# A change to a kernel

A Trainium2 kernel in raw Bass. Each change is traced through the code before it is run; then its result is given, and at the end why.

## The inputs

From the reference program:

~~~python
kernel_name = 'mk_prb_d1_jaxref_r8_0e0523'
~~~

The reference program's inputs, by name, type and shape:

~~~text
L0_attn_x: float32 [32, 256, 128]
L0_attn_Wq: float32 [128, 128]
L0_attn_bq: float32 [128]
L0_attn_Wk: float32 [128, 128]
L0_attn_bk: float32 [128]
L0_attn_Wv: float32 [128, 128]
L0_attn_bv: float32 [128]
L0_attn_Wl: float32 [128, 128]
L0_attn_bl: float32 [128]
L0_attn_Wo: float32 [128, 128]
L0_attn_bo: float32 [128]
L0_ffn_gate_w: float32 [128, 8]
L0_ffn_gate_b: float32 [8]
L0_ffn_w1: float32 [8, 128, 512]
L0_ffn_b1: float32 [8, 512]
L0_ffn_w2: float32 [8, 512, 128]
L0_ffn_b2: float32 [8, 128]
L0_ffn_ln_g: float32 [128]
L0_ffn_ln_b: float32 [128]
~~~

## The kernel

This version passes the check below.

~~~python
from contextlib import ExitStack
import numpy as np
import concourse.bass as bass
from concourse import mybir
from concourse.alu_op_type import AluOpType as ALU
F32 = mybir.dt.float32
F32R = mybir.dt.float32r
ACT = mybir.ActivationFunctionType
AX = mybir.AxisListType
P = 128
D = 128
SEQ = 256
BLK = 512
T = BLK // P
H = 16
HD = D // H
PL = H // 4
E = 8
FF = 512
FC = FF // P
NCH = E * FC
EPS = 1e-5
TEMP = 0.9
SCALE = 1.0 / float(np.sqrt(HD))
RING = 10
HRING = 4
LAG = 8
PSLOTS = 2
UNITS = H
MAX0 = 10
NORM_AT = 5
WO_AT = 8
MT_AT = 28
STAGE = 6
DOWN_AT = (-1, -1, -1, 0, 1, 2, 3, 4)
GT_AT = 1
ACCT_AT = 6
XT_AT = 8
QK_AT = 11
UP0_AT = 13
def build(nc, x, wq, bq, wk, bk, wv, bv, wl, wlp, bl, blp, wo, bo, gate_w, gate_b, w1, b1t, w2, b2t,
          ln_g, ln_b, out):
    NB = x.shape[0] * x.shape[1] // BLK
    x_blk = x.rearrange("(b s) (p u) d -> b p s (u d)", s=2, u=2)
    out_blk = out.rearrange("(b s) (p u) d -> b p s (u d)", s=2, u=2)
    with ExitStack() as ctx:
        def sb(name, shape, dt=F32):
            return ctx.enter_context(nc.sbuf_tensor(name, shape, dt))
        def ps(name, shape):
            return ctx.enter_context(nc.psum_tensor(name, shape, F32))
        def sem(name):
            return ctx.enter_context(nc.semaphore(name))
        q_dram = nc.dram_tensor("q_dram", [4, 32, PL, BLK], F32).ap()
        k_dram = nc.dram_tensor("k_dram", [4, 32, PL, BLK], F32).ap()
        m_dram = nc.dram_tensor("m_dram", [4, PL, BLK], F32).ap()
        g_dram = nc.dram_tensor("g_dram", [E, BLK], F32).ap()
        o_dram = nc.dram_tensor("o_dram", [4, 32, PL, BLK], F32).ap()
        w1_hi, w1_lo = sb("w1_hi", [P, NCH, P], F32R), sb("w1_lo", [P, NCH, P], F32R)
        w2_hi, w2_lo = sb("w2_hi", [P, NCH, P], F32R), sb("w2_lo", [P, NCH, P], F32R)
        wq_hi, wq_lo = sb("wq_hi", [P, D], F32R), sb("wq_lo", [P, D], F32R)
        wk_hi, wk_lo = sb("wk_hi", [P, D], F32R), sb("wk_lo", [P, D], F32R)
        wv_hi, wv_lo = sb("wv_hi", [P, D], F32R), sb("wv_lo", [P, D], F32R)
        gw_hi, gw_lo = sb("gw_hi", [P, E], F32R), sb("gw_lo", [P, E], F32R)
        wo_sb = sb("wo_sb", [P, D])
        cols = sb("cols", [P, 4])
        bv_col = sb("bv_col", [P, 1])
        b1_sb = sb("b1_sb", [P, NCH])
        b2_sb = sb("b2_sb", [P, E])
        gb_bc = sb("gb_bc", [P, E])
        v_bias = sb("v_bias", [P, D])
        res_bias = sb("res_bias", [P, D])
        lng_bc = sb("lng_bc", [P, D])
        ident = sb("ident", [P, P])
        gw_raw = sb("gw_raw", [P, E])
        before = sb("before", [P, E, E])
        pause = sb("pause", [P, 1])
        half = sb("half", [P, T])
        x_sb = sb("x_sb", [P, T, D])
        stats, mv, vare, rstd = sb("stats", [P, T, 6]), sb("mv", [P, T, 2]), sb("vare", [P, T]), sb("rstd", [P, T])
        xn = sb("xn", [P, T, D])
        xT_next = sb("xT_next", [P, 2, BLK], F32R)
        xT = sb("xT", [P, 2, BLK], F32R)
        Qs, Ks = sb("Qs", [P, PL, BLK], F32R), sb("Ks", [P, PL, BLK], F32R)
        V1 = sb("V1", [P, T, H, 2 * HD])
        mx = sb("mx", [P, T, H])
        mT = sb("mT", [H, BLK], F32R)
        prob = sb("prob", [P, PSLOTS, 2, BLK])
        o_sb = sb("o_sb", [P, PL, BLK])
        num, den = sb("num", [P, BLK]), sb("den", [P, BLK])
        xres, base = sb("xres", [P, T, D]), sb("base", [P, T, D])
        z, gexp, gate = sb("z", [P, T, E]), sb("gexp", [P, T, E]), sb("gate", [P, T, E])
        keep, gmax, gsum = sb("keep", [P, T, E]), sb("gmax", [P, T]), sb("gsum", [P, T])
        cmp_a, cmp_b = sb("cmp_a", [P, T, E, E]), sb("cmp_b", [P, T, E, E])
        gT = sb("gT", [E, BLK])
        G = sb("G", [P, E, BLK])
        h = sb("h", [P, HRING, BLK])
        h_hi, h_lo = sb("h_hi", [P, RING, BLK], F32R), sb("h_lo", [P, RING, BLK], F32R)
        q_hl, k_hl = h_hi[:, STAGE:STAGE + 2, :], h_hi[:, STAGE + 2:STAGE + 4, :]
        y_g, accT = sb("y_g", [P, BLK]), sb("accT", [P, BLK])
        stats2, mv2, vare2, rstd2 = sb("stats2", [P, T, 6]), sb("mv2", [P, T, 2]), sb("vare2", [P, T]), sb("rstd2", [P, T])
        fin = sb("fin", [P, T, D])
        up_ps = ps("up_ps", [P, 2, BLK])
        y_ps = ps("y_ps", [P, 2, BLK])
        s_ps = ps("s_ps", [P, 2, 2, BLK])
        a_ps, b_ps = y_ps[:, 0, :], y_ps[:, 1, :]
        mT_ps = s_ps[0:H, 0, 0, :]
        w_in = sem("w_in")
        stage_in = [sem("stage_in0"), sem("stage_in1")]
        stage_used = sem("stage_used")
        small_ready = sem("small_ready")
        const_ready = sem("const_ready")
        dve_const = sem("dve_const")
        w_hi_done = sem("w_hi_done")
        setup_pe = sem("setup_pe")
        x_in = sem("x_in")
        ln1_step = sem("ln1_step")
        rstd_ready = sem("rstd_ready")
        xn_ready = sem("xn_ready")
        xres_ready = sem("xres_ready")
        xT_ps_ready = sem("xT_ps_ready")
        xT_step = sem("xT_step")
        qkvg_ps = sem("qkvg_ps")
        strips_set = sem("strips_set")
        strips_stored = sem("strips_stored")
        qk_split = sem("qk_split")
        v_ready = sem("v_ready")
        z_step = sem("z_step")
        keep_step = sem("keep_step")
        qk_stored = sem("qk_stored")
        qk_loaded = sem("qk_loaded")
        scores_ready = sem("scores_ready")
        max_done = sem("max_done")
        mT_ps_ready = sem("mT_ps_ready")
        mT_ready = sem("mT_ready")
        m_stored = sem("m_stored")
        m_loaded = sem("m_loaded")
        exp_done = sem("exp_done")
        av_done = sem("av_done")
        o_out = sem("o_out")
        o_stored = sem("o_stored")
        o_loaded = sem("o_loaded")
        norm_step = sem("norm_step")
        wo_ps_ready = sem("wo_ps_ready")
        base_ready = sem("base_ready")
        gexp_ready = sem("gexp_ready")
        gate_step = sem("gate_step")
        gT_ps_ready = sem("gT_ps_ready")
        gT_ready = sem("gT_ready")
        g_stored = sem("g_stored")
        g_loaded = sem("g_loaded")
        xT_moved = sem("xT_moved")
        up_done = sem("up_done")
        gelu_done = sem("gelu_done")
        lo_done = sem("lo_done")
        down_done = sem("down_done")
        acc_step = sem("acc_step")
        accT_ps_ready = sem("accT_ps_ready")
        ln2_step = sem("ln2_step")
        rstd2_ready = sem("rstd2_ready")
        fin_step = sem("fin_step")
        out_done = sem("out_done")
        W_SMALL = 16 * 18
        LN1, LN2, ZST, KEEP, GST, NORM = 3, 4, 3, 6, 4, 2
        ACC = 2 * E
        def unit(n):
            return n // 4, n % 2 * 2, n // 2 % 2
        def has_max_unit(n):
            return MAX0 <= n < MAX0 + UNITS
        w1_v = w1.rearrange("e d f -> d e f")
        w2_v = w2.rearrange("e (c p) d -> p (e c) d", p=P)
        halves = [w1_v[:, 0:4, :], w1_v[:, 4:8, :], w2_v[:, 0:16, :], w2_v[:, 16:32, :]]
        block = ctx.enter_context(nc.Block())
        @block.sync
        def _(sp):
            for dst, src in ((cols[:, 0:1], bq), (cols[:, 1:2], bk), (cols[:, 2:3], blp), (bv_col[:, :], bv),
                             (xn[:, 0, :], wq), (xn[:, 1, :], wk), (xn[:, 2, :], wv), (xn[:, 3, :], wl),
                             (xres[:, 0, :], wlp), (wo_sb[:, :], wo), (gw_raw[:, :], gate_w), (b1_sb[:, :], b1t),
                             (b2_sb[:, :], b2t), (gb_bc[:, :], gate_b.partition_broadcast(P)),
                             (xres[:, 1, :], bl.partition_broadcast(P)), (res_bias[:, :], bo.partition_broadcast(P)),
                             (xres[:, 2, :], ln_b.partition_broadcast(P)), (lng_bc[:, :], ln_g.partition_broadcast(P))):
                sp.dma_start(dst, src).then_inc(w_in, 16)
            sp.dma_start(x_sb[:, :, :].rearrange("p (s u) d -> p s (u d)", s=2), x_blk[0]).then_inc(x_in, 16)
            for n in range(2):
                sp.dma_start(G[:, 4 * n:4 * n + 4, :], halves[n]).then_inc(stage_in[n], 16)
            def store_qk():
                for dram, t, src in ((q_dram, q_hl, (0, 0, 1)), (k_dram, k_hl, (0, 1, 0))):
                    for c in range(3):
                        sp.dma_start(dram[:, 8 * c:8 * c + 8, :, :].rearrange("j r g n -> (r g) j n"),
                                     t[:, src[c], :].bitcast(F32)).then_inc(qk_stored, 16)
            def load_qk():
                sp.dma_start(Qs[:, :, :].bitcast(F32), q_dram.rearrange("j r g n -> (j r) g n")).then_inc(qk_loaded, 16)
                sp.dma_start(Ks[:, :, :].bitcast(F32), k_dram.rearrange("j r g n -> (j r) g n")).then_inc(qk_loaded, 16)
            def block_moves(b, x_next, first=False, last=False):
                s = (lambda v: v) if isinstance(b, int) else sp.snap
                w_split, w_qks, w_max = s(b * 4 + 8), s(b * 96 + 192), s(b + 1)
                w_16, w_scores = s(b * 16 + 16), s(b * 2 * UNITS + 2 * UNITS)
                w_olast = s(b * 4 + 4)
                w_acc, w_up, w_xt = s(b * ACC), s(b * NCH), s(b * 2 + 2)
                sp.wait_ge(mT_ready, w_max)
                sp.dma_start(m_dram.rearrange("j g n -> (j g) n"), mT[:, :].bitcast(F32)).then_inc(m_stored, 16)
                sp.wait_ge(m_stored, w_16)
                sp.dma_start(Qs[24:P:32, :, :].bitcast(F32), m_dram).then_inc(m_loaded, 16)
                sp.wait_ge(xn_ready, w_max)
                sp.wait_ge(xres_ready, w_max)
                sp.dma_start(x_sb[:, :, :].rearrange("p (s u) d -> p s (u d)", s=2), x_next).then_inc(x_in, 16)
                if not first:
                    sp.wait_ge(up_done, w_up)
                else:
                    sp.wait_ge(xT_step, w_xt)
                sp.dma_start(xT[:, :, :].bitcast(F32), xT_next[:, :, :].bitcast(F32)).then_inc(xT_moved, 16)
                sp.wait_ge(gT_ready, w_max)
                sp.dma_start(g_dram, gT[:, :]).then_inc(g_stored, 16)
                sp.wait_ge(g_stored, w_16)
                if not first:
                    sp.wait_ge(acc_step, w_acc)
                sp.dma_start(G[:, :, :], g_dram.partition_broadcast(P)).then_inc(g_loaded, 16)
                if not last:
                    sp.wait_ge(qk_split, w_split)
                    store_qk()
                sp.wait_ge(o_out, w_olast)
                sp.dma_start(o_dram.rearrange("j r g n -> (j r) g n"), o_sb[:, :, :]).then_inc(o_stored, 16)
                sp.wait_ge(o_stored, w_16)
                sp.dma_start(num[:, :], o_dram[:, 0:8, :, :].rearrange("j r g n -> (r g) j n")).then_inc(o_loaded, 16)
                sp.dma_start(den[:, :], o_dram[:, 8:16, :, :].rearrange("j r g n -> (r g) j n")).then_inc(o_loaded, 16)
                if not last:
                    sp.wait_ge(qk_stored, w_qks)
                    sp.wait_ge(scores_ready, w_scores)
                    load_qk()
            sp.wait_ge(strips_set, 1)
            sp.dma_start(q_dram.rearrange("j r g n -> (j r) g n"), Ks[:, :, :].bitcast(F32)).then_inc(strips_stored, 16)
            sp.dma_start(k_dram.rearrange("j r g n -> (j r) g n"), Ks[:, :, :].bitcast(F32)).then_inc(strips_stored, 16)
            sp.wait_ge(strips_stored, 32)
            sp.wait_ge(qk_split, 4)
            store_qk()
            sp.wait_ge(qk_stored, 96)
            load_qk()
            block_moves(0, x_blk[1], first=True)
            with sp.Fori(0, NB - 2) as i:
                block_moves(i + 1, x_blk[2:NB][i])
            block_moves(NB - 1, x_blk[NB - 1], last=True)
        @block.gpsimd
        def _(pool):
            nc.gpsimd.memset(ident[:, :], 0.0)
            nc.gpsimd.memset(before[:, :, :], 1.0)
            nc.gpsimd.memset(half[:, :], -0.5).then_inc(const_ready, 1)
            pool.wait_ge(const_ready, 1)
            nc.gpsimd.affine_select(out=ident[:, :], in_=ident[:, :], compare_op=ALU.not_equal, fill=1.0,
                                    base=0, pattern=[[-1, P]], channel_multiplier=1).then_inc(const_ready, 1)
            nc.gpsimd.affine_select(out=before[:, :, :], in_=before[:, :, :], compare_op=ALU.is_gt, fill=0.0,
                                    base=0, pattern=[[1, E], [-1, E]], channel_multiplier=0).then_inc(const_ready, 1)
            pool.wait_ge(const_ready, 3)
            def rstd_of(b):
                pool.wait_ge(ln1_step, b * LN1 + 3)
                nc.gpsimd.tensor_tensor(rstd[:, :], vare[:, :], half[:, :], ALU.pow).then_inc(rstd_ready, 1)
            def residual(b, first):
                if not first:
                    pool.wait_ge(base_ready, b)
                pool.wait_ge(x_in, b * 16 + 16)
                nc.gpsimd.tensor_tensor(xres[:, :, :], x_sb[:, :, :], res_bias[:, :].unsqueeze(1).broadcast_to((P, T, D)),
                                        ALU.add).then_inc(xres_ready, 1)
            def low_part(b, n):
                pool.wait_ge(gelu_done, b * 2 * NCH + 2 * n + 2)
                if n >= RING:
                    pool.wait_ge(down_done, b * NCH + n - RING + 1)
                nc.gpsimd.tensor_tensor(h_lo[:, n % RING, :], h[:, n % HRING, :], h_hi[:, n % RING, :].bitcast(F32),
                                        ALU.subtract).then_inc(lo_done, 1)
            def rstd2_of(b):
                pool.wait_ge(ln2_step, b * LN2 + 3)
                nc.gpsimd.tensor_tensor(rstd2[:, :], vare2[:, :], half[:, :], ALU.pow).then_inc(rstd2_ready, 1)
            def result(b):
                pool.wait_ge(ln2_step, b * LN2 + 4)
                nc.gpsimd.tensor_tensor(fin[:, :, :], fin[:, :, :], lng_bc[:, :].unsqueeze(1).broadcast_to((P, T, D)),
                                        ALU.mult).then_inc(fin_step, 1)
                pool.wait_ge(fin_step, b * 2 + 1)
                nc.gpsimd.tensor_tensor(fin[:, :, :], fin[:, :, :], base[:, :, :], ALU.add).then_inc(fin_step, 1)
            pool.sem_inc(out_done, 16)
            pool.wait_ge(small_ready, 1)
            rstd_of(0)
            residual(0, True)
            rstd_of(1)
            with pool.Fori(0, NB - 1) as i:
                for n in range(NCH):
                    low_part(i, n)
                    if n == WO_AT + 1:
                        residual(i + 1, False)
                rstd_of(i + 2)
                rstd2_of(i)
                result(i)
            for n in range(NCH):
                low_part(NB - 1, n)
            rstd2_of(NB - 1)
            result(NB - 1)
        @block.scalar
        def _(act):
            act.wait_ge(small_ready, 1)
            def gate_exp(b):
                act.wait_ge(z_step, b * ZST + 2)
                nc.scalar.activation(gexp[:, :, :], z[:, :, :], ACT.Exp, scale=1.0 / TEMP).then_inc(gexp_ready, 1)
            def softmax_exp(b, n):
                act.wait_ge(scores_ready, b * 2 * UNITS + UNITS + n + 1)
                if n >= PSLOTS:
                    act.wait_ge(av_done, b * UNITS + n - PSLOTS + 1)
                nc.scalar.activation(prob[:, n % PSLOTS], s_ps[:, n % 2], ACT.Exp, scale=SCALE).then_inc(exp_done, 1)
            def gelu(b, n, stage_free):
                act.wait_ge(up_done, b * NCH + n + 1)
                if n >= HRING:
                    act.wait_ge(lo_done, b * NCH + n - HRING + 1)
                nc.scalar.activation(h[:, n % HRING, :], up_ps[:, n % 2, :], ACT.Gelu, bias=b1_sb[:, n:n + 1]).then_inc(gelu_done, 1)
                if n == STAGE:
                    act.wait_ge(*stage_free)
                if n >= RING:
                    act.wait_ge(down_done, b * NCH + n - RING + 1)
                nc.scalar.activation(h_hi[:, n % RING, :], up_ps[:, n % 2, :], ACT.Gelu, bias=b1_sb[:, n:n + 1]).then_inc(gelu_done, 1)
            def softmax_phase(b):
                gate_exp(b)
                for n in range(UNITS):
                    softmax_exp(b, n)
            def store_out(b):
                act.wait_ge(fin_step, b * 2 + 2)
                act.dma_start(out_blk[b], fin[:, :, :].rearrange("p (s u) d -> p s (u d)", s=2)).then_inc(out_done, 16)
            for n in range(2):
                act.wait_ge(stage_used, n + 1)
                act.dma_start(G[:, 4 * n:4 * n + 4, :].rearrange("p a (b c) -> p (a b) c", c=P),
                              halves[2 + n]).then_inc(stage_in[n], 16)
            softmax_phase(0)
            with act.Fori(0, NB - 1) as i:
                for n in range(NCH):
                    gelu(i, n, (qk_stored, i * 96 + 192))
                softmax_phase(i + 1)
                store_out(i)
            for n in range(NCH):
                gelu(NB - 1, n, (qk_split, NB * 4 + 4))
            store_out(NB - 1)
            act.wait_ge(out_done, 16 * NB + 16)
        @block.vector
        def _(dve):
            def setup():
                count = [0]
                def step(ins):
                    count[0] += 1
                    ins.then_inc(dve_const, 1)
                def stepped():
                    dve.wait_ge(dve_const, count[0])
                nc.vector.memset(Ks[:, :, :].bitcast(F32), -1.0).then_inc(strips_set, 1)
                nc.vector.memset(up_ps[:, :, :], 0.0)
                step(nc.vector.memset(V1[:, :, :, HD:2 * HD], 1.0))
                dve.wait_ge(w_in, W_SMALL)
                step(nc.vector.tensor_copy(base[:, 0, :], bv_col[:, :].broadcast_to((P, D))))
                assert count[0] == 2
                nc.vector.tensor_copy(wq_hi[:, :], xn[:, 0, :])
                step(nc.vector.tensor_copy(gw_hi[:, :], gw_raw[:, :]))
                stepped()
                nc.vector.tensor_tensor(wq_lo[:, :], xn[:, 0, :], wq_hi[:, :].bitcast(F32), ALU.subtract)
                nc.vector.tensor_tensor(gw_lo[:, :], gw_raw[:, :], gw_hi[:, :].bitcast(F32), ALU.subtract)
                nc.vector.tensor_tensor(res_bias[:, :], res_bias[:, :], xres[:, 2, :], ALU.add)
                dve.wait_ge(setup_pe, 1)
                nc.vector.tensor_copy(base[:, 1:3, :], a_ps[:, 0:2 * D].rearrange("p (a b) -> p a b", a=2)).then_inc(dve_const, 1)
                count[0] += 1
                assert count[0] == 4
                dve.wait_ge(setup_pe, 2)
                nc.vector.tensor_copy(wk_hi[:, :], b_ps[:, 0:D])
                step(nc.vector.tensor_copy(wv_hi[:, :], b_ps[:, D:2 * D]))
                stepped()
                nc.vector.tensor_tensor(wk_lo[:, :], b_ps[:, 0:D], wk_hi[:, :].bitcast(F32), ALU.subtract)
                nc.vector.tensor_tensor(wv_lo[:, :], b_ps[:, D:2 * D], wv_hi[:, :].bitcast(F32), ALU.subtract)
                nc.vector.tensor_tensor(v_bias[:, :], b_ps[:, 2 * D:3 * D], xres[:, 1, :], ALU.add)
                nc.vector.tensor_tensor(cols[:, 3:4], b_ps[:, 3 * D:3 * D + 1], cols[:, 2:3], ALU.add).then_inc(small_ready, 1)
                dve.wait_ge(small_ready, 1)
            def split_w(n):
                stage = G[:, 4 * (n % 2):4 * (n % 2) + 4, :].rearrange("p a (b c) -> p (a b) c", c=P)
                hi, lo = ((w1_hi, w1_lo), (w2_hi, w2_lo))[n // 2]
                at = slice(16 * (n % 2), 16 * (n % 2) + 16)
                dve.wait_ge(stage_in[n % 2], 16 * (n // 2) + 16)
                nc.vector.tensor_copy(hi[:, at, :], stage).then_inc(w_hi_done, 1)
                dve.wait_ge(w_hi_done, n + 1)
                nc.vector.tensor_tensor(lo[:, at, :], stage, hi[:, at, :].bitcast(F32), ALU.subtract).then_inc(stage_used, 1)
            def norm_stats(b, src, st, agg, ve, steps, per):
                for t in range(T):
                    last = nc.vector.bn_stats(st[:, t, :], src(t))
                last.then_inc(steps, 1)
                dve.wait_ge(steps, b * per + 1)
                nc.vector.memset(pause[:, :], 0.0)
                for t in range(T):
                    last = nc.vector.bn_aggr(agg[:, t, :], st[:, t, :])
                last.then_inc(steps, 1)
                dve.wait_ge(steps, b * per + 2)
                nc.vector.tensor_scalar(ve[:, :], agg[:, :, 1], EPS, None, ALU.add).then_inc(steps, 1)
            def ln1_stats(b):
                dve.wait_ge(x_in, b * 16 + 16)
                norm_stats(b, lambda t: x_sb[:, t, :], stats, mv, vare, ln1_step, LN1)
            def ln1_apply(b):
                dve.wait_ge(rstd_ready, b + 1)
                for t in range(T):
                    last = nc.vector.tensor_scalar(xn[:, t, :], x_sb[:, t, :], mv[:, t, 0:1], rstd[:, t:t + 1],
                                                   ALU.subtract, ALU.mult)
                last.then_inc(xn_ready, 1)
            def take_xT(b, first):
                dve.wait_ge(xT_ps_ready, b + 1)
                if not first:
                    dve.wait_ge(xT_moved, b * 16)
                nc.vector.tensor_copy(xT_next[:, 0, :], b_ps).then_inc(xT_step, 1)
                dve.wait_ge(xT_step, b * 2 + 1)
                nc.vector.tensor_tensor(xT_next[:, 1, :], b_ps, xT_next[:, 0, :].bitcast(F32),
                                        ALU.subtract).then_inc(xT_step, 1)
            def split_qk(b):
                for m, (ps_, bias, hl) in enumerate(((a_ps, cols[:, 0:1], q_hl), (b_ps, cols[:, 3:4], k_hl))):
                    dve.wait_ge(qkvg_ps, b * 4 + m + 1)
                    nc.vector.tensor_scalar(hl[:, 0, :], ps_, bias, None, ALU.add).then_inc(qk_split, 1)
                    dve.wait_ge(qk_split, b * 4 + 2 * m + 1)
                    nc.vector.scalar_tensor_tensor(hl[:, 1, :], ps_, bias, hl[:, 0, :].bitcast(F32), ALU.add,
                                                   ALU.subtract).then_inc(qk_split, 1)
            def take_v(b, first):
                dve.wait_ge(qkvg_ps, b * 4 + 3)
                nc.vector.tensor_tensor(V1[:, :, :, 0:HD], a_ps.rearrange("p (t h d) -> p t h d", t=T, h=H),
                                        v_bias[:, :].rearrange("p (h d) -> p h d", h=H).unsqueeze(1).broadcast_to((P, T, H, HD)),
                                        ALU.add).then_inc(v_ready, 1)
            def take_logits(b):
                dve.wait_ge(qkvg_ps, b * 4 + 4)
                nc.vector.tensor_tensor(z[:, :, :], b_ps[:, 0:T * E].rearrange("p (t e) -> p t e", t=T),
                                        gb_bc[:, :].unsqueeze(1).broadcast_to((P, T, E)), ALU.add).then_inc(z_step, 1)
                dve.wait_ge(z_step, b * ZST + 1)
                nc.vector.tensor_reduce(gmax[:, :], z[:, :, :], axis=AX.X, op=ALU.max).then_inc(keep_step, 1)
                mine = z[:, :, :].unsqueeze(3).broadcast_to((P, T, E, E))
                other = z[:, :, :].unsqueeze(2).broadcast_to((P, T, E, E))
                nc.vector.tensor_tensor(cmp_a[:, :, :, :], other, mine, ALU.is_equal).then_inc(keep_step, 1)
                nc.vector.tensor_tensor(cmp_b[:, :, :, :], other, mine, ALU.is_gt).then_inc(keep_step, 1)
                dve.wait_ge(keep_step, b * KEEP + 2)
                nc.vector.tensor_tensor(cmp_a[:, :, :, :].rearrange("p t e f -> p t (e f)"),
                                        cmp_a[:, :, :, :].rearrange("p t e f -> p t (e f)"),
                                        before[:, :, :].rearrange("p e f -> p (e f)").unsqueeze(1).broadcast_to((P, T, E * E)),
                                        ALU.mult).then_inc(keep_step, 1)
                dve.wait_ge(keep_step, b * KEEP + 4)
                nc.vector.tensor_tensor(cmp_a[:, :, :, :], cmp_a[:, :, :, :], cmp_b[:, :, :, :], ALU.add).then_inc(keep_step, 1)
                dve.wait_ge(keep_step, b * KEEP + 5)
                nc.vector.tensor_reduce(keep[:, :, :], cmp_a[:, :, :, :], axis=AX.X, op=ALU.add).then_inc(keep_step, 1)
                nc.vector.tensor_tensor(z[:, :, :], z[:, :, :], gmax[:, :].unsqueeze(2).broadcast_to((P, T, E)),
                                        ALU.subtract).then_inc(z_step, 1)
                dve.wait_ge(keep_step, b * KEEP + 6)
                nc.vector.tensor_scalar(keep[:, :, :], keep[:, :, :], 1.5, None, ALU.is_lt).then_inc(z_step, 1)
            def take_max(b, n):
                g, j, s = unit(n)
                dve.wait_ge(scores_ready, b * 2 * UNITS + n + 1)
                heads = slice(4 * j + g, 4 * j + g + 5, 4)
                nc.vector.tensor_reduce(mx[:, 2 * s:2 * s + 2, heads].rearrange("p u j -> p j u"),
                                        s_ps[:, n % 2].rearrange("p j (u k) -> p j u k", u=2),
                                        axis=AX.X, op=ALU.max).then_inc(max_done, 1)
            def take_mT(b, first):
                dve.wait_ge(mT_ps_ready, b + 1)
                if not first:
                    dve.wait_ge(m_stored, b * 16)
                nc.vector.tensor_copy(mT[:, :], mT_ps).then_inc(mT_ready, 1)
            def gates(b):
                dve.wait_ge(gexp_ready, b + 1)
                nc.vector.tensor_tensor(gexp[:, :, :], gexp[:, :, :], keep[:, :, :], ALU.mult).then_inc(gate_step, 1)
                dve.wait_ge(gate_step, b * GST + 1)
                nc.vector.tensor_reduce(gsum[:, :], gexp[:, :, :], axis=AX.X, op=ALU.add).then_inc(gate_step, 1)
                dve.wait_ge(gate_step, b * GST + 2)
                nc.vector.reciprocal(gsum[:, :], gsum[:, :]).then_inc(gate_step, 1)
                dve.wait_ge(gate_step, b * GST + 3)
                nc.vector.tensor_tensor(gate[:, :, :], gexp[:, :, :], gsum[:, :].unsqueeze(2).broadcast_to((P, T, E)),
                                        ALU.mult).then_inc(gate_step, 1)
            def take_gT(b, first):
                dve.wait_ge(gT_ps_ready, b + 1)
                if not first:
                    dve.wait_ge(g_stored, b * 16)
                nc.vector.tensor_copy(gT[:, :], up_ps[0:E, 1, :]).then_inc(gT_ready, 1)
            def take_o(b, g, first):
                dve.wait_ge(av_done, b * UNITS + 4 * g + 4)
                if g == 0 and not first:
                    dve.wait_ge(o_stored, b * 16)
                nc.vector.tensor_copy(o_sb[:, g, :], up_ps[:, g % 2, :]).then_inc(o_out, 1)
            def attn_norm(b):
                dve.wait_ge(o_loaded, b * 32 + 32)
                nc.vector.reciprocal(den[:, :], den[:, :]).then_inc(norm_step, 1)
                dve.wait_ge(norm_step, b * NORM + 1)
                nc.vector.tensor_tensor(num[:, :], num[:, :], den[:, :], ALU.mult).then_inc(norm_step, 1)
            def attn_add(b):
                dve.wait_ge(wo_ps_ready, b + 1)
                dve.wait_ge(xres_ready, b + 1)
                dve.wait_ge(lo_done, b * NCH + 1)
                nc.vector.tensor_tensor(base[:, :, :], b_ps.rearrange("p (t d) -> p t d", t=T), xres[:, :, :],
                                        ALU.add).then_inc(base_ready, 1)
            def gate_y(b, e):
                if e == 0:
                    dve.wait_ge(g_loaded, b * 16 + 16)
                dve.wait_ge(down_done, b * NCH + FC * (e + 1))
                if e >= 2:
                    dve.wait_ge(acc_step, b * ACC + 2 * e - 1)
                dst = accT[:, :] if e == 0 else y_g[:, :]
                nc.vector.scalar_tensor_tensor(dst, y_ps[:, e % 2, :], b2_sb[:, e:e + 1], G[:, e, :], ALU.add, ALU.mult).then_inc(acc_step, 1)
            def add_y(b, e):
                if e == 0:
                    return
                dve.wait_ge(acc_step, b * ACC + 2 * e)
                nc.vector.tensor_tensor(accT[:, :], accT[:, :], y_g[:, :], ALU.add).then_inc(acc_step, 2 if e == E - 1 else 1)
            def ln2_stats(b):
                dve.wait_ge(accT_ps_ready, b + 1)
                norm_stats(b, lambda t: a_ps[:, t * D:(t + 1) * D], stats2, mv2, vare2, ln2_step, LN2)
            def ln2_apply(b):
                dve.wait_ge(rstd2_ready, b + 1)
                dve.wait_ge(out_done, b * 16 + 16)
                for t in range(T):
                    last = nc.vector.tensor_scalar(fin[:, t, :], a_ps[:, t * D:(t + 1) * D], mv2[:, t, 0:1],
                                                   rstd2[:, t:t + 1], ALU.subtract, ALU.mult)
                last.then_inc(ln2_step, 1)
            setup()
            ln1_stats(0)
            ln1_apply(0)
            take_xT(0, True)
            split_qk(0)
            take_v(0, True)
            take_logits(0)
            for n in range(4):
                split_w(n)
            for n in range(UNITS):
                take_max(0, n)
            take_mT(0, True)
            gates(0)
            take_gT(0, True)
            ln1_stats(1)
            ln1_apply(1)
            take_o(0, 0, True)
            take_o(0, 1, True)
            take_xT(1, False)
            take_o(0, 2, True)
            split_qk(1)
            take_o(0, 3, True)
            with dve.Fori(0, NB - 1) as i:
                for n in range(NCH):
                    if n == 1:
                        take_v(i + 1, False)
                        take_logits(i + 1)
                    if n == NORM_AT:
                        attn_norm(i)
                    if n == WO_AT:
                        attn_add(i)
                    if n > LAG and (n - LAG) % FC == 0:
                        gate_y(i, (n - LAG) // FC - 1)
                    if has_max_unit(n):
                        take_max(i + 1, n - MAX0)
                    if n > LAG and (n - LAG) % FC == 0:
                        add_y(i, (n - LAG) // FC - 1)
                    if n == MT_AT:
                        take_mT(i + 1, False)
                gate_y(i, E - 3)
                add_y(i, E - 3)
                gates(i + 1)
                gate_y(i, E - 2)
                add_y(i, E - 2)
                take_gT(i + 1, False)
                ln1_stats(i + 2)
                take_o(i + 1, 0, False)
                gate_y(i, E - 1)
                add_y(i, E - 1)
                ln1_apply(i + 2)
                ln2_stats(i)
                take_o(i + 1, 1, False)
                ln2_apply(i)
                take_xT(i + 2, False)
                take_o(i + 1, 2, False)
                split_qk(i + 2)
                take_o(i + 1, 3, False)
            last_b = NB - 1
            attn_norm(last_b)
            attn_add(last_b)
            for e in range(E):
                gate_y(last_b, e)
                add_y(last_b, e)
            ln2_stats(last_b)
            ln2_apply(last_b)
        @block.tensor
        def _(pe):
            def split_product(dst, w_hi, w_lo, m_hi, m_lo, first=True, last=True):
                nc.tensor.matmul(dst, w_hi, m_hi, start=first, stop=False)
                nc.tensor.matmul(dst, w_lo, m_hi, start=False, stop=False)
                return nc.tensor.matmul(dst, w_hi, m_lo, start=False, stop=last)
            def setup():
                pe.wait_ge(const_ready, 3)
                pe.wait_ge(w_in, W_SMALL)
                nc.tensor.transpose(a_ps[:, 0:D], xn[:, 1, :], ident[:, :])
                nc.tensor.transpose(a_ps[:, D:2 * D], xn[:, 2, :], ident[:, :]).then_inc(setup_pe, 1)
                pe.wait_ge(dve_const, 4)
                nc.tensor.matmul(b_ps[:, 0:D], base[:, 1, :], xres[:, 0, :], start=True, stop=True)
                nc.tensor.matmul(b_ps[:, D:2 * D], base[:, 2, :], xn[:, 3, :], start=True, stop=True)
                nc.tensor.matmul(b_ps[:, 2 * D:3 * D], base[:, 0, :], xn[:, 3, :], start=True, stop=True)
                nc.tensor.matmul(b_ps[:, 3 * D:3 * D + 1], xres[:, 0, :], cols[:, 1:2], start=True, stop=True).then_inc(setup_pe, 1)
                pe.wait_ge(small_ready, 1)
            def make_xT(b, b_ps_used=None):
                if b_ps_used is not None:
                    pe.wait_ge(*b_ps_used)
                pe.wait_ge(xn_ready, b + 1)
                for t in range(T):
                    last = nc.tensor.transpose(b_ps[:, t * P:(t + 1) * P], xn[:, t, :], ident[:, :])
                last.then_inc(xT_ps_ready, 1)
            def make_qk(b, a_ps_used=None):
                pe.wait_ge(xT_step, b * 2 + 2)
                if a_ps_used is not None:
                    pe.wait_ge(*a_ps_used)
                split_product(a_ps, wq_hi[:, :], wq_lo[:, :], xT_next[:, 0, :], xT_next[:, 1, :]).then_inc(qkvg_ps, 1)
                split_product(b_ps, wk_hi[:, :], wk_lo[:, :], xT_next[:, 0, :], xT_next[:, 1, :]).then_inc(qkvg_ps, 1)
            def make_v_logits(b):
                pe.wait_ge(qk_split, b * 4 + 2)
                for t in range(T):
                    tok = slice(t * P, (t + 1) * P)
                    last = split_product(a_ps[:, tok], xT_next[:, 0, tok], xT_next[:, 1, tok], wv_hi[:, :], wv_lo[:, :])
                last.then_inc(qkvg_ps, 1)
                pe.wait_ge(qk_split, b * 4 + 4)
                for t in range(T):
                    tok = slice(t * P, (t + 1) * P)
                    last = split_product(b_ps[:, t * E:(t + 1) * E], xT_next[:, 0, tok], xT_next[:, 1, tok], gw_hi[:, :], gw_lo[:, :])
                last.then_inc(qkvg_ps, 1)
            def max_scores(b, n):
                g, j, s = unit(n)
                if n == 0:
                    pe.wait_ge(qk_loaded, b * 32 + 32)
                if n >= 2:
                    pe.wait_ge(max_done, b * UNITS + n - 1)
                for u in range(2):
                    for d in range(2):
                        rows = slice(32 * (j + d), 32 * (j + d) + 24)
                        last = nc.tensor.matmul(s_ps[:, n % 2, d, u * SEQ:(u + 1) * SEQ],
                                                Qs[rows, g, s * SEQ + u * P:s * SEQ + (u + 1) * P],
                                                Ks[rows, g, s * SEQ:(s + 1) * SEQ], start=True, stop=True)
                last.then_inc(scores_ready, 1)
            def make_mT(b):
                pe.wait_ge(max_done, b * UNITS + UNITS)
                for t in range(T):
                    last = nc.tensor.transpose(mT_ps[:, t * P:(t + 1) * P], mx[:, t, :], ident[:, :])
                last.then_inc(mT_ps_ready, 1)
            def soft_scores(b, n):
                g, j, s = unit(n)
                if n == 0:
                    pe.wait_ge(m_loaded, b * 16 + 16)
                if n >= 2:
                    pe.wait_ge(exp_done, b * UNITS + n - 1)
                for u in range(2):
                    for d in range(2):
                        rows = slice(32 * (j + d), 32 * (j + d) + 25)
                        last = nc.tensor.matmul(s_ps[:, n % 2, d, u * SEQ:(u + 1) * SEQ],
                                                Ks[rows, g, s * SEQ + u * P:s * SEQ + (u + 1) * P],
                                                Qs[rows, g, s * SEQ:(s + 1) * SEQ], start=True, stop=True)
                last.then_inc(scores_ready, 1)
            def weigh(b, n):
                g, j, s = unit(n)
                if n == 4:
                    pe.wait_ge(gT_ready, b + 1)
                if n % 4 == 0 and g >= 2:
                    pe.wait_ge(o_out, b * PL + g - 1)
                pe.wait_ge(exp_done, b * UNITS + n + 1)
                for u in range(2):
                    for d in range(2):
                        rows = slice(32 * (j + d), 32 * (j + d) + 2 * HD)
                        last = nc.tensor.matmul(up_ps[rows, g % 2, s * SEQ:(s + 1) * SEQ], V1[:, 2 * s + u, 4 * (j + d) + g, :],
                                                prob[:, n % PSLOTS, d, u * SEQ:(u + 1) * SEQ], start=u == 0, stop=u == 1)
                last.then_inc(av_done, 1)
            def make_gT(b):
                pe.wait_ge(gate_step, b * GST + 4)
                for t in range(T):
                    last = nc.tensor.transpose(up_ps[0:E, 1, t * P:(t + 1) * P], gate[:, t, :], ident[:, :])
                last.then_inc(gT_ps_ready, 1)
            def attn_out(b, b_ps_used):
                pe.wait_ge(norm_step, b * NORM + 2)
                pe.wait_ge(*b_ps_used)
                for t in range(T):
                    last = nc.tensor.matmul(b_ps[:, t * D:(t + 1) * D], num[:, t * P:(t + 1) * P], wo_sb[:, :],
                                            start=True, stop=True)
                last.then_inc(wo_ps_ready, 1)
            def up(b, n):
                if n == 0:
                    pe.wait_ge(xT_moved, b * 16 + 16)
                if n < 2:
                    pe.wait_ge(o_out, b * PL + PL - 1 + n)
                else:
                    pe.wait_ge(gelu_done, b * 2 * NCH + 2 * n - 2)
                split_product(up_ps[:, n % 2, :], w1_hi[:, n, :], w1_lo[:, n, :], xT[:, 0, :], xT[:, 1, :]).then_inc(up_done, 1)
            def down(b, n, a_ps_used=None):
                e, c = n // FC, n % FC
                pe.wait_ge(lo_done, b * NCH + n + 1)
                if n == 0:
                    pe.wait_ge(*a_ps_used)
                if c == 0 and e == 1:
                    pe.wait_ge(base_ready, b + 1)
                if c == 0 and e >= 2:
                    pe.wait_ge(acc_step, b * ACC + max(1, 2 * (e - 2)))
                split_product(y_ps[:, e % 2, :], w2_hi[:, n, :], w2_lo[:, n, :], h_hi[:, n % RING, :], h_lo[:, n % RING, :],
                              first=c == 0, last=c == FC - 1).then_inc(down_done, 1)
            def make_accT(b):
                pe.wait_ge(acc_step, b * ACC + ACC)
                for t in range(T):
                    last = nc.tensor.transpose(a_ps[:, t * D:(t + 1) * D], accT[:, t * P:(t + 1) * P], ident[:, :])
                last.then_inc(accT_ps_ready, 1)
            def softmax_phase(b, former=None):
                def deferred(n):
                    for m, at in enumerate(DOWN_AT):
                        if at == n and former is not None:
                            down(former, NCH - LAG + m)
                deferred(-1)
                soft_scores(b, 0)
                soft_scores(b, 1)
                for n in range(UNITS):
                    if n + 2 < UNITS:
                        soft_scores(b, n + 2)
                    weigh(b, n)
                    if n == GT_AT:
                        make_gT(b)
                    deferred(n)
                    if former is not None and n == ACCT_AT:
                        make_accT(former)
                    if n == XT_AT:
                        make_xT(b + 1, (z_step, 1) if former is None else None)
                    if n == QK_AT:
                        make_qk(b + 1, (v_ready, 1) if former is None else (ln2_step, former * LN2 + LN2))
                    if n == UP0_AT:
                        if former is None:
                            pe.wait_ge(stage_used, 4)
                        up(b, 0)
            setup()
            make_xT(0)
            make_qk(0)
            make_v_logits(0)
            for n in range(UNITS):
                max_scores(0, n)
            make_mT(0)
            softmax_phase(0)
            with pe.Fori(0, NB - 1) as i:
                for n in range(NCH):
                    if n > 0:
                        up(i, n)
                    if n == 1:
                        make_v_logits(i + 1)
                    if has_max_unit(n):
                        max_scores(i + 1, n - MAX0)
                    if n >= LAG:
                        down(i, n - LAG, (v_ready, i + 2))
                    if n == WO_AT:
                        attn_out(i, (z_step, i * ZST + ZST + 1))
                    if n == MT_AT:
                        make_mT(i + 1)
                softmax_phase(i + 1, i)
            for n in range(NCH):
                if n > 0:
                    up(NB - 1, n)
                if n == WO_AT:
                    attn_out(NB - 1, (qk_split, NB * 4 + 4))
                if n >= LAG:
                    down(NB - 1, n - LAG, (qk_split, NB * 4 + 2))
            for n in range(NCH - LAG, NCH):
                down(NB - 1, n)
            make_accT(NB - 1)
def kernel(**inputs):
    import concourse.bacc as _bacc
    from concourse import mybir as _mybir
    from concourse.bass_utils import run_bass_kernel_spmd as _run
    a = {n: np.ascontiguousarray(v) for n, v in inputs.items()}
    chan = np.arange(D).reshape(4, PL, HD).transpose(2, 1, 0).reshape(-1)
    laid = {
        "x": a["L0_attn_x"],
        "wq": a["L0_attn_Wq"][:, chan], "bq": a["L0_attn_bq"][chan].reshape(D, 1),
        "wk": a["L0_attn_Wk"], "bk": a["L0_attn_bk"].reshape(D, 1),
        "wv": a["L0_attn_Wv"], "bv": a["L0_attn_bv"].reshape(D, 1),
        "wl": a["L0_attn_Wl"], "wlp": a["L0_attn_Wl"][:, chan],
        "bl": a["L0_attn_bl"], "blp": a["L0_attn_bl"][chan].reshape(D, 1),
        "wo": a["L0_attn_Wo"][chan, :], "bo": a["L0_attn_bo"],
        "gate_w": a["L0_ffn_gate_w"], "gate_b": a["L0_ffn_gate_b"],
        "w1": a["L0_ffn_w1"], "b1t": a["L0_ffn_b1"].reshape(NCH, P).T,
        "w2": a["L0_ffn_w2"], "b2t": a["L0_ffn_b2"].T,
        "ln_g": a["L0_ffn_ln_g"], "ln_b": a["L0_ffn_ln_b"],
    }
    nc = _bacc.Bacc("TRN2", target_bir_lowering=False, num_devices=1)
    arrays, args = {}, []
    for name, v in laid.items():
        v = np.ascontiguousarray(v)
        arrays["in_" + name] = v
        args.append(nc.dram_tensor("in_" + name, v.shape, _mybir.dt.from_np(v.dtype), kind="ExternalInput").ap())
    out = nc.dram_tensor("out", a["L0_attn_x"].shape, _mybir.dt.float32, kind="ExternalOutput").ap()
    build(nc, *args, out)
    r = _run(nc, [arrays], core_ids=[0])
    return r.results[0]["out"]
~~~

## The check

Each version is built for the chip and then run in the instruction-level simulator with its race detector on. The run must end, and the outputs must be finite and agree with the reference within bounds. A version can fail by a data race, a semaphore race, a deadlock, NaN or inf, wrong values, a read of memory that it has not written, or a refusal by the build. The simulator fills memory that was never written with NaN and refuses most reads of bytes that still belong to an earlier tile. The race detector takes semaphore waits and drains, with what follows from them, as order. Queue order serves between TensorE's matmuls and transposes, except in the row-tile case below; on another engine it does not order a compute instruction's write after an earlier compute instruction's read, whatever the distance. It also counts as data races, when nothing orders them, two engines on one PSUM bank and 32-partition quadrant, reads included; two matmuls from different row tiles of one tiling mode into one bank and quadrant; and two Pool instructions in which different Q7 cores both read or both write the same 16 partitions, the cores being counted from each operand's start partition. A wait on an engine's compute instruction covers its earlier compute instructions. Most reads of SBUF or PSUM bytes last written under another tensor's name are refused, padding included.

## Change 1, to the kernel above

~~~diff
--- before.py
+++ after.py
@@ -188,13 +188,17 @@
                         sp.dma_start(dram[:, 8 * c:8 * c + 8, :, :].rearrange("j r g n -> (r g) j n"),
                                      t[:, src[c], :].bitcast(F32)).then_inc(qk_stored, 16)
             def load_qk():
-                sp.dma_start(Qs[:, :, :].bitcast(F32), q_dram.rearrange("j r g n -> (j r) g n")).then_inc(qk_loaded, 16)
-                sp.dma_start(Ks[:, :, :].bitcast(F32), k_dram.rearrange("j r g n -> (j r) g n")).then_inc(qk_loaded, 16)
+                for planes in (slice(0, PL // 2), slice(PL // 2, PL)):
+                    for strips, dram in ((Qs, q_dram), (Ks, k_dram)):
+                        sp.dma_start(strips[:, planes, :].bitcast(F32),
+                                     dram[:, :, planes, :].rearrange("j r g n -> (j r) g n")).then_inc(qk_loaded, 16)
+            def store_o(planes):
+                sp.dma_start(o_dram[:, :, planes, :].rearrange("j r g n -> (j r) g n"), o_sb[:, planes, :]).then_inc(o_stored, 16)
             def block_moves(b, x_next, first=False, last=False):
                 s = (lambda v: v) if isinstance(b, int) else sp.snap
                 w_split, w_qks, w_max = s(b * 4 + 8), s(b * 96 + 192), s(b + 1)
                 w_16, w_scores = s(b * 16 + 16), s(b * 2 * UNITS + 2 * UNITS)
-                w_olast = s(b * 4 + 4)
+                w_ohalf, w_olast, w_o2 = s(b * 4 + 2), s(b * 4 + 4), s(b * 32 + 32)
                 w_acc, w_up, w_xt = s(b * ACC), s(b * NCH), s(b * 2 + 2)
                 sp.wait_ge(mT_ready, w_max)
                 sp.dma_start(m_dram.rearrange("j g n -> (j g) n"), mT[:, :].bitcast(F32)).then_inc(m_stored, 16)
@@ -214,12 +218,14 @@
                 if not first:
                     sp.wait_ge(acc_step, w_acc)
                 sp.dma_start(G[:, :, :], g_dram.partition_broadcast(P)).then_inc(g_loaded, 16)
+                sp.wait_ge(o_out, w_ohalf)
+                store_o(slice(0, PL // 2))
                 if not last:
                     sp.wait_ge(qk_split, w_split)
                     store_qk()
                 sp.wait_ge(o_out, w_olast)
-                sp.dma_start(o_dram.rearrange("j r g n -> (j r) g n"), o_sb[:, :, :]).then_inc(o_stored, 16)
-                sp.wait_ge(o_stored, w_16)
+                store_o(slice(PL // 2, PL))
+                sp.wait_ge(o_stored, w_o2)
                 sp.dma_start(num[:, :], o_dram[:, 0:8, :, :].rearrange("j r g n -> (r g) j n")).then_inc(o_loaded, 16)
                 sp.dma_start(den[:, :], o_dram[:, 8:16, :, :].rearrange("j r g n -> (r g) j n")).then_inc(o_loaded, 16)
                 if not last:
@@ -467,7 +473,7 @@
             def take_o(b, g, first):
                 dve.wait_ge(av_done, b * UNITS + 4 * g + 4)
                 if g == 0 and not first:
-                    dve.wait_ge(o_stored, b * 16)
+                    dve.wait_ge(o_stored, b * 32)
                 nc.vector.tensor_copy(o_sb[:, g, :], up_ps[:, g % 2, :]).then_inc(o_out, 1)
             def attn_norm(b):
                 dve.wait_ge(o_loaded, b * 32 + 32)
@@ -612,7 +618,9 @@
             def max_scores(b, n):
                 g, j, s = unit(n)
                 if n == 0:
-                    pe.wait_ge(qk_loaded, b * 32 + 32)
+                    pe.wait_ge(qk_loaded, b * 64 + 32)
+                if n == UNITS // 2:
+                    pe.wait_ge(qk_loaded, b * 64 + 64)
                 if n >= 2:
                     pe.wait_ge(max_done, b * UNITS + n - 1)
                 for u in range(2):
~~~

### Trace

1. The diff in order.
 - `load_qk`: two DMAs become four, in the order Qs planes 0-1, Ks planes 0-1, Qs planes 2-3, Ks planes 2-3. Each adds 16 to `qk_loaded`.
 - `store_o(planes)`: new helper that writes half of `o_sb` to `o_dram` and adds 16 to `o_stored`.
 - `block_moves` values: `w_ohalf` = 4b+2 and `w_o2` = 32b+32 are added.
 - `block_moves` body: the first half store goes before `store_qk`, the second goes after `o_out` reaches 4b+4, and the wait is now `o_stored` >= 32b+32.
 - `take_o`: the wait at g == 0 becomes `o_stored` >= 32b.
 - `max_scores`: waits on `qk_loaded` at 64b+32 for n == 0 and 64b+64 for n == 8.

2. Shapes. `dram[:, :, planes, :]` has shape [4, 32, 2, 512]. The j step is 32*4*512 and the r step is 4*512, so `(j r)` merges to 128 rows of step 2048. The strip side is [128, 2, 512], written through a F32 bitcast as before. `o_dram[:, :, planes, :]` against `o_sb[:, planes, :]` matches the same way. These are plain copies on SP, without cast or transpose. No SBUF is added.

3. Totals of `o_stored`. Block 0 adds 16 + 16 = 32, and `wait_ge(o_stored, w_o2)` asks 32. Block 1 asks 64, and the last block 32*NB. `take_o(b, 0)` asks 32b, which is 32 for b = 1: everything block 0 issued. Could a later increment fill that count? Block 1's first store needs `o_out` >= 6, which `take_o(1, 1)` gives after `take_o(1, 0)` on DVE, so no. The SP wait for 32b+32 likewise covers every store issued so far, with none following before it. Both waits can only be met by all the increments.

4. Does the early store overwrite `o_dram` while the former block's `num` and `den` loads still read it? The store of block b waits `o_out` >= 4b+2. On DVE `attn_norm(b-1)` waits `o_loaded` at 32b, both loads, before `take_o(b, 0)` in the same loop body. Loads finish, DVE passes, `o_out` rises, SP stores. That order is by semaphores.

5. Does the early store read finished planes of `o_sb`? `o_out` at 4b+2 means planes 0 and 1 are copied. Planes 2 and 3 are written during the store, but they are different bytes. The second half waits 4b+4. The reuse of plane 0 in the next block waits 32(b+1), both stores. Each plane is covered.

6. Could the new SP wait close a cycle? Block 0: DVE runs `take_o(0,0)`, `take_o(0,1)`, then `take_xT(1)`, which waits `xT_moved` >= 16. SP issues the xT move before the new wait, so DVE gets through. `split_qk(1)` comes after `take_o(0,1)` and so does its consumer `store_qk`. A middle block: SP first waits `acc_step` >= b*16, given by `add_y(b-1, 7)`, which DVE runs before `take_o(b,1)`; then `o_out` 4b+2 arrives. `take_o` needs `av_done` from units 0 to 7, and none of those waits for `store_qk` of the next block. In the last block `last=True` skips `store_qk`, and the `take_o` calls have run in the loop's final trip. No cycle.

7. The reads guarded by `qk_loaded`. With `unit(n)`, g = n // 4, so units 0-7 read planes 0 and 1, units 8-15 planes 2 and 3. Plane assignment agrees with the two waits: 32 is meant to stand for the first two DMAs, and 64 for all four.

8. Question: can 32 be reached without the first two DMAs having landed? `load_qk` issues four DMAs back to back with no wait between them, all with `.then_inc(qk_loaded, 16)`. For block 0 the count starts at 0 and the four can bring it to 64. Any two full increments, or a mixture of partial ones, make 32. For example, early engine completions of Qs planes 2-3 can fill the count to 32 while Ks planes 0-1 is still under way.

9. Does queue order on SP rescue it? The Trainium skill's page on DMA bandwidth and descriptors says that a transfer spreads over up to 16 engines finishing independently, that completion is not FIFO per issuing engine, and that with two DMAs in flight on one semaphore a later one's early engine completions can fill the count for an earlier one. Here each transfer has 128 rows outermost on the SBUF side, and all four are in flight together. Nothing on SP waits between the second and third DMA.

10. Does another wait on PE cover the first pair? Before `max_scores(0, 0)` PE waits `qk_split` in `make_v_logits`, which concerns the staging split and not the load. In the loop `max_scores(i+1, 0)` at n = 10 follows `up`, `down` and `attn_out` waits. `attn_out` waits `norm_step`, from `o_loaded`, whose DMAs precede `load_qk` in the SP stream. None follows the load. So the wait at 64b+32 is the sole guard for the first reads of `Qs[rows, 0, ...]` and `Ks[rows, 0, ...]`, and it has four candidate increments.

11. The old version waited for 32 with exactly two loads of 16 outstanding, so its total was unambiguous. The other shared DMA semaphores wait for complete sums: `w_in` 16*18, `qk_stored` 96 per block, `o_loaded` 32 per block. `stage_in` is split in two for its two concurrent streams. The new n == 8 wait at 64b+64 is a complete sum and sound.

12. Remaining reuse. `load_qk` for the next block still waits `scores_ready` at `w_scores`, so the strips are free. The m row write into `Qs[24:P:32]` follows `mT_ready`, which follows all sixteen max units and thus the full 64. The next `store_qk` into `q_dram` follows `split_qk` of the next block, which DVE reaches after `take_max` of unit 15. These stay ordered.

13. Weighing. The o-store half of the change holds. The wait `pe.wait_ge(qk_loaded, b * 64 + 32)` can be met by increments of different DMAs, already in block 0 and on every schedule, since all four are issued with no wait between them. The matmuls behind it then read strips not known to have landed, a data race following from the same flaw; the ambiguous wait itself is met first. The forecast is a semaphore race on `qk_loaded`.

Verdict before the run: it fails with a semaphore race (chance of passing: 6 in 100).

### Result

The version failed with a semaphore race.

~~~text
SemaphoreRace: PE (I-1747) waits for semaphore $124 qk_loaded >= 32, which can be met by SP (I-85) (incremented it to 16), SP (I-86) (incremented it to 32) and also by SP (I-87) (incremented it to 48), SP (I-88) (incremented it to 64): on hardware the wait may pass after either.
~~~

## Trying a fix

Step 8, supported by steps 9 and 10, found this fault: PE I-1747 waits `qk_loaded` >= 32 in `max_scores(0, 0)`, while SP I-85 to I-88 bring 64. The first pair of loads needs its own semaphore, so the overlap can stay.

~~~diff
--- before.py
+++ after.py
@@ -129,4 +129,5 @@
         qk_stored = sem("qk_stored")
         qk_loaded = sem("qk_loaded")
+        qk_loaded_hi = sem("qk_loaded_hi")
         scores_ready = sem("scores_ready")
         max_done = sem("max_done")
@@ -189,8 +190,8 @@
                                      t[:, src[c], :].bitcast(F32)).then_inc(qk_stored, 16)
             def load_qk():
-                for planes in (slice(0, PL // 2), slice(PL // 2, PL)):
+                for planes, loaded in ((slice(0, PL // 2), qk_loaded), (slice(PL // 2, PL), qk_loaded_hi)):
                     for strips, dram in ((Qs, q_dram), (Ks, k_dram)):
                         sp.dma_start(strips[:, planes, :].bitcast(F32),
-                                     dram[:, :, planes, :].rearrange("j r g n -> (j r) g n")).then_inc(qk_loaded, 16)
+                                     dram[:, :, planes, :].rearrange("j r g n -> (j r) g n")).then_inc(loaded, 16)
             def store_o(planes):
                 sp.dma_start(o_dram[:, :, planes, :].rearrange("j r g n -> (j r) g n"), o_sb[:, planes, :]).then_inc(o_stored, 16)
@@ -619,7 +620,7 @@
                 g, j, s = unit(n)
                 if n == 0:
-                    pe.wait_ge(qk_loaded, b * 64 + 32)
+                    pe.wait_ge(qk_loaded, b * 32 + 32)
                 if n == UNITS // 2:
-                    pe.wait_ge(qk_loaded, b * 64 + 64)
+                    pe.wait_ge(qk_loaded_hi, b * 32 + 32)
                 if n >= 2:
                     pe.wait_ge(max_done, b * UNITS + n - 1)
~~~

Each semaphore now gets two increments of 16 per block and is waited at 32b+32, a complete sum. The next block's loads wait `scores_ready` at `w_scores`, after both PE waits, so no later increment can fill either. One more semaphore is used. The remaining risk is a fault in the `o_stored` half that the first message hid; its waits are complete sums and `o_out` orders its stores, so passing is likely. Chance of passing: 93 in 100.

The patched version passed the check.

The patched version passed the check; it was not run on a chip. The patch cures the fault: `qk_loaded` now counts the loads of planes 0-1 and `qk_loaded_hi` those of planes 2-3. It costs one semaphore and gives up no overlap and no part of the change. Asking for all 64 at n == 0 would also have mended it, but by giving up the early start on planes 0-1.

## Why change 1 failed

The message reports that increments of different DMAs can meet the wait. The Trainium skill's page on DMA bandwidth and descriptors gives the rule behind it: completion is not FIFO per issuing engine, and a later DMA sharing a semaphore can fill the count of an earlier one. Before the change two loads were outstanding and the wait asked for both. By that page a chip could be harmed too: the first `max_scores` matmuls could read planes 0-1 of `Qs` or `Ks` before they land.

The trace in hindsight. The forecast of a semaphore race was right. Step 8 decided it, step 9 removed queue order as a defence and step 10 found no other wait covering the load. The patched version keeps the split `store_o`, the `w_o2` wait and the `take_o` wait at `b * 32`, so its pass bears out steps 3 to 6 for the check. It also keeps the plane split of step 7.

To carry over. When one DMA load is split so that a consumer can start on the first part, check that a wait for a partial sum cannot be filled by the later part's increments on the same semaphore; issue order on the queue does not settle it.
